# A change to a kernel

A Trainium2 kernel in raw Bass. Each change is traced through the code before it is run; then its result is given, and at the end why.

## The inputs

The reference program's inputs, by name, type and shape:

~~~text
x: float32 [2, 512, 144]
cond_1152: float32 [2, 144]
L0_cond_W_qkv: float32 [144, 432]
L0_cond_b_qkv: float32 [432]
L0_cond_W_proj: float32 [144, 144]
L0_cond_b_proj: float32 [144]
L0_cond_W_fc1: float32 [144, 576]
L0_cond_b_fc1: float32 [576]
L0_cond_W_fc2: float32 [576, 144]
L0_cond_b_fc2: float32 [144]
L0_cond_W_ada: float32 [144, 864]
L0_cond_b_ada: float32 [864]
L1_cond_Wq: float32 [144, 144]
L1_cond_Wk: float32 [144, 144]
L1_cond_Wv: float32 [144, 144]
L1_cond_Wp: float32 [144, 144]
L1_cond_bp: float32 [144]
L1_cond_W1: float32 [144, 576]
L1_cond_b1: float32 [576]
L1_cond_W2: float32 [576, 144]
L1_cond_b2: float32 [144]
L1_cond_Wa: float32 [144, 864]
L1_cond_ba: float32 [864]
~~~

## The kernel

This version passes the check below. Parts that the changes do not touch are left out, as marked.

~~~python
import concourse.bass as bass
import concourse.mybir as mybir
from contextlib import ExitStack
F32 = mybir.dt.float32
F32R = mybir.dt.float32r
BF16 = mybir.dt.bfloat16
ALU = mybir.AluOpType
ACT = mybir.ActivationFunctionType
AX = mybir.AxisListType
P = 128
B, T, C = 2, 512, 144
L = 2
H = 16
D = C // H
FF = 4 * C
NT = T // P
R = C - P
NG = 4
HG = H // NG
FW = [128, 128, 128, 128, FF - 512]
NF = len(FW)
VW = D + 1
CT = 32
SR = 96
CHUNKS = [(0, 4), (4, 11), (11, H)]
NC = len(CHUNKS)
STRIP = P // 2
SLOTS = 6
EPS = 1e-6
SCALE = float(D) ** -0.5
NEG = -1e30
GELU_C = 0.7978845608028654
GELU_A = 0.044715
MROW = SLOTS * D
KROWS = MROW + 3
SH, SC, GA = 0, 1, 2
def tiles(s):
    return ((0, NT), (0, NT // 2), (NT // 2, NT))[s]
def part_with(l, b, i):
    return i + 1 if (l, b) == (L - 1, B - 1) else 0
def head_items(l, b):
    return ([("stats", l, b, 0, 0), ("norm", l, b, 0, 0), ("hr", l, b, 0, 0), ("hT", l, b, 0, 0, 0), ("hT", l, b, 0, 1, 0)]
            + [("qk", l, b, c) for c in range(NC)] + [("v", l, b, i) for i in range(2)])
def mlp_items(l, b, s):
    items = []
    for c in range(NF + 2 - l):
        if c < NF:
            items.append(("fc1", l, b, c, s))
        if l == 0 and c >= 1 and c - 1 < NF:
            items.append(("tanh", l, b, c - 1, s))
        if c >= 2 - l:
            items.append(("gate", l, b, c - 2 + l, s))
    return items
def tail_items(l, b):
    if part_with(l, b, 0) == 0:
        return ([("aT", l, b, r, 0) for r in range(2)] + [("proj", l, b, i) for i in range(2)]
                + [("stats", l, b, 1, 0), ("norm", l, b, 1, 0), ("hr", l, b, 1, 0), ("hT", l, b, 1, 0, 0), ("hT", l, b, 1, 1, 0)]
                + mlp_items(l, b, 0) + [("fc2", l, b, i) for i in range(2)])
    items = [("aT", l, b, r, s) for s in (1, 2) for r in range(2)]
    items += [("proj", l, b, 0), ("stats", l, b, 1, 1), ("proj", l, b, 1), ("norm", l, b, 1, 1), ("hr", l, b, 1, 1), ("stats", l, b, 1, 2),
              ("hT", l, b, 1, 0, 1), ("hT", l, b, 1, 1, 1), ("norm", l, b, 1, 2), ("hr", l, b, 1, 2), ("hT", l, b, 1, 0, 2), ("hT", l, b, 1, 1, 2)]
    return items + mlp_items(l, b, 1) + mlp_items(l, b, 2) + [("fc2", l, b, i) for i in range(2)]
EARLY = ([("acol", 0, 1), ("acol", 1, 0), ("acol", 1, 1)] + [("agate", l, b) for l in range(L) for b in range(B)])
SIDE = ([("stats", 0, 0, 0, 0), ("wsplit", 0), ("acol", 0, 0)] + head_items(0, 0)[1:] + EARLY + head_items(0, 1)
        + tail_items(0, 0) + head_items(1, 0) + tail_items(0, 1) + head_items(1, 1)
        + tail_items(1, 0) + tail_items(1, 1))
WEIGHTS = ([("fcs", 0), ("stackw", 1), ("fcs", 1)] + [("gated", l, b) for l in range(L) for b in range(B)])
GROUPS = L * B * NG
BANKS = 7
UNITS = [(t, j) for t in range(NT) for j in range(HG)]
LAST = len(UNITS) - 1
def width(c):
    return 2 * D * (CHUNKS[c][1] - CHUNKS[c][0])
def column(c):
    return 2 * D * CHUNKS[c][0]
def chunks_of(g):
    h0, h1 = g % NG * HG, g % NG * HG + HG
    return [c for c, (a, z) in enumerate(CHUNKS) if a < h1 and h0 < z]
def layer(g):
    return g // (B * NG)
def keys_of(l, qt):
    return (qt + 1) * P if l else T
def first_query(l, kt):
    return kt * P if l else 0
def freed_by(item):
    kind = item[0]
    if kind in ("hT", "aT", "mT", "scores") or kind == "fc1" and item[1] == 0:
        return "ACT", item
    return "DVE", ("gate", *item[1:]) if kind == "fc1" else item
def steps():
    out = []
    def add(stream, engine, item, ns, *after):
        out.append((stream, engine, item, ns, after))
    loaded = {("acol", 0, 0): 6400, ("stats", 0, 0, 0, 0): 4800, ("wsplit", 0): 6800, ("stats", 0, 1, 0, 0): 8000,
              ("acol", 0, 1): 9000, ("acol", 1, 0): 14000, ("fcs", 0): 19000, ("stackw", 1): 34000, ("fcs", 1): 42000,
              ("gated", 0, 0): 40000, ("gated", 0, 1): 40000, ("gated", 1, 0): 50000, ("gated", 1, 1): 50000}
    norm = None
    for item in SIDE + WEIGHTS:
        kind, l, *rest = item
        b = rest[0] if rest else 0
        size = 0.5 if kind in ("stats", "norm", "hr", "hT", "aT", "fc1", "tanh", "gate") and rest[-1] else 1
        stream = "side" if item in SIDE else "weights"
# ... lines 103 to 106 left out
            add(stream, "PE", item, 980, loaded.get(item, 0))
            add(stream, "DVE", item, 550, ("PE", item))
        elif kind == "gated":
            add(stream, "POOL", item, 3800, ("DVE", ("agate", l, b)), loaded[item])
        elif kind == "v":
            add(stream, "PE", item, 640, *(("ACT", ("hT", l, b, 0, r, 0)) for r in range(2)))
            add(stream, "DVE", item, 370, ("PE", item), *([("PE", ("pv", (b + 1) * NG - 1, NT - 1))] if l else []))
        elif kind == "proj":
            add(stream, "PE", item, 980, *(("ACT", ("aT", l, b, r, part_with(l, b, rest[-1]))) for r in range(2)), ("POOL", ("gated", l, b)))
            add(stream, "DVE", item, 400, ("PE", item))
        elif kind == "fc2":
            add(stream, "PE", item, 2460, ("DVE", ("gate", l, b, NF - 1, part_with(l, b, rest[-1]))))
# ... lines 119 to 121 left out
        elif kind == "wsplit":
            add(stream, "DVE", item, 1300, loaded[item])
        elif kind == "stackw":
            add(stream, "POOL", item, 3000, loaded.get(item, 0))
        elif kind == "fcs":
            add(stream, "POOL", item, 4800, loaded.get(item, 0))
        elif kind == "stats":
            k, t0, t1 = rest[1], *tiles(rest[2])
            last = ("proj", l, b) if k else ("fc2", l - 1, b)
# ... lines 131 to 147 left out
            add("side", "ACT", item, ((560 if r else 720) * size + 60), ("PE", item), *([] if r else [("DVE", ("acol", l, k))]))
        elif kind == "qk":
            add("side", "PE", item, 1150, *(("ACT", ("hT", l, b, 0, r, 0)) for r in range(2)),
                ("POOL", ("stackw", 1)) if l else ("DVE", ("wsplit", 0)))
            add("side", "ACT", item, 520, ("PE", item))
            add("side", "DVE", item, 1800, ("ACT", item))
            c = rest[1]
# ... lines 155 to 163 left out
        elif kind == "fc1":
            c = rest[1]
            mlp = [("DVE", ("gate", *((l, 0) if b else (l - 1, 1)), c, 0))] if l or b else []
            add("side", "PE", item, 1100 * size, *(("ACT", ("hT", l, b, 1, r, rest[-1])) for r in range(2)), ("POOL", ("fcs", l)))
            add("side", "ACT", item, (430 * size + 90) * (1 if l else 2), ("PE", item), *mlp)
            if l == 0:
                add("side", "DVE", item, 540 * size + 80, ("ACT", item))
# ... lines 171 to 174 left out
    for g in range(GROUPS):
        l, b = layer(g), g // NG % B
        for u, (t, j) in enumerate(UNITS):
            w = keys_of(l, t)
            add("max", "PE", ("max", g, u), w / 2.4 + 10 + 55 * l, *(("DMA", ("rows", l, b, c)) for c in chunks_of(g)))
            add("max", "DVE", ("max", g, u), w / 0.96 + 75, ("PE", ("max", g, u | l)),
                *([("POOL", ("msplit", g - 2))] if g >= 2 else []))
        add("shift", "POOL", ("msplit", g), 1000, ("DVE", ("max", g, LAST)), *([("PE", ("mT", g - 1))] if g else []))
        add("shift", "PE", ("mT", g), 250, ("POOL", ("msplit", g)))
        add("shift", "ACT", ("mT", g), 520, ("PE", ("mT", g)))
        add("rows", "POOL", ("mT", g), 3500, ("ACT", ("mT", g)))
        for u, (kt, j) in enumerate(UNITS):
            w = T - first_query(l, kt)
            k = g * NT + kt
            add("attend", "PE", ("scores", g, u), w / 2.4 + 10 + 55 * l, ("POOL", ("mT", g)))
            add("attend", "ACT", ("scores", g, u), w / 1.2 + 80, ("PE", ("scores", g, u | l)),
                *([("PE", ("pv", (k - 2) // NT, (k - 2) % NT))] if k >= 2 else []))
            if j == HG - 1:
                add("gather", "PE", ("pv", g, kt), w * 1.67 + 100, ("ACT", ("scores", g, u)),
                    *([("ACT", ("oT", g - 1))] if g and kt == 0 else []))
        add("gather", "ACT", ("oT", g), 520, ("PE", ("pv", g, NT - 1)), *([("PE", ("o", g - 1))] if g else []))
        add("gather", "PE", ("o", g), 560, ("ACT", ("oT", g)))
        add("gather", "DVE", ("o", g), 550, ("PE", ("o", g)))
    return out
ENGINES = ("PE", "ACT", "DVE", "POOL", "SP", "DMA")
COLD = 36000
HOLD = {"attend": 4, "max": 4, "shift": 1}
OTHERS, CALM = 2, 5
HASTE = {"head": (2000, 80000, 80000, 20000), "tail": (80000, 80000, 0, 20000), "gather": (0, 0, 0, 10000), "shift": (10000, 20000, 2000, 3000), "max": (-3000, 0, 0, 0)}
HANDOVER = 160
def haste(stream, item):
    if stream == "side":
        heads = item[0] in ("stats", "norm", "hr", "hT") and item[3] == 0 or item[0] in ("qk", "v", "wsplit") or item[0] in ("acol", "agate")
        return HASTE["head" if heads else "tail"][item[1] * B + (item[2] if len(item) > 2 else 0)]
    return HASTE[stream][item[1] // NG] if stream in HASTE else 0
def plan():
    queues, cost, after, behind, inf = {}, {}, {}, {}, float("inf")
    for stream, engine, item, ns, follows in steps():
# ... lines 213 to 219 left out
    def chain_from(step):
        stack = [step]
        while stack:
            top = stack[-1]
            open_ones = [x for x in behind.get(top, []) if x not in urgency]
            if open_ones:
                stack.extend(open_ones)
            else:
                urgency[top] = cost[top] + max([urgency[x] for x in behind.get(top, [])], default=0)
                stack.pop()
# ... lines 230 to 235 left out
    bank, before, holder = {}, {}, [(None, None)] * BANKS
# ... lines 237 to 273 left out
        start, _, engine, stream, item, k = best
# ... lines 275 to 289 left out
ORDER, BANK, BEFORE, PLANNED = plan()
def ordinals(kinds):
    return {item: n for n, item in enumerate((item for item in SIDE if item[0] in kinds), 1)}
def two_block_kernel(nc, a, out):
    ctx = ExitStack()
    def sb(name, shape, dt=F32):
        return ctx.enter_context(nc.sbuf_tensor(name, shape, dt))
    def ps(name, shape):
        return ctx.enter_context(nc.psum_tensor(name, shape, F32))
    def sem(name):
        return ctx.enter_context(nc.semaphore(name))
    with ctx:
        ident = sb("ident", [P, P])
        identb = sb("identb", [P, P], BF16)
        mask_qk = sb("mask_qk", [P, P], BF16)
        mask_kq = sb("mask_kq", [P, P], BF16)
        onesb = sb("onesb", [STRIP, T], BF16)
        raw = [sb(f"raw{l}", [P, 3 * C]) for l in range(L)]
        raw_r = [sb(f"raw_r{l}", [R + 1, 3 * C]) for l in range(L)]
        w_s = [sb(f"w_s{l}", [SR, 3 * C], F32R) for l in range(L)]
        w_r = [sb(f"w_r{l}", [R + 1, 3 * C]) for l in range(L)]
        w_qk = [sb(f"w_qk{l}", [P, 2 * C]) for l in range(L)]
        w_fc1 = [sb(f"w_fc1{l}", [P, FF]) for l in range(L)]
        raw_f = [sb(f"raw_f{l}", [R + 1, FF]) for l in range(L)]
        w_fc1_s = [sb(f"w_fc1_s{l}", [SR, FF], F32R) for l in range(L)]
        w_proj = [sb(f"w_proj{l}", [P, C]) for l in range(L)]
        w_proj_r = [sb(f"w_proj_r{l}", [R + 1, C]) for l in range(L)]
        w_fc2 = [sb(f"w_fc2{l}", [P, NF, C]) for l in range(L)]
        g_proj = [[sb(f"g_proj{l}{b}", [P, C]) for b in range(B)] for l in range(L)]
        g_proj_r = [[sb(f"g_proj_r{l}{b}", [R + 1, C]) for b in range(B)] for l in range(L)]
# ... lines 320 to 329 left out
        X = [sb(f"X{b}", [P, NT, C]) for b in range(B)]
# ... lines 331 to 338 left out
        hT = sb("hT", [P, T])
        hT_s = sb("hT_s", [SR, T], F32R)
        parts = sb("parts", [P, NC, 3, T], BF16)
        rest = sb("rest", [P, T])
        QS = [sb(f"QS{b}", [P, H // 2, T], BF16) for b in range(B)]
        KS = [sb(f"KS{b}", [P, H // 2, T], BF16) for b in range(B)]
        V = [sb(f"V{b}", [P, NT, H, VW]) for b in range(B)]
        probs = sb("probs", [P, 2, HG, T])
        negm = sb("negm", [P, 2, NT, HG])
        mrest = sb("mrest", [P, NT, HG])
        msp = sb("msp", [P, NT, 2, 3, 2], BF16)
        mT = sb("mT", [3 * HG, 2, T], BF16)
        OT = sb("OT", [P, T])
        rden = sb("rden", [P, NT, HG])
        at = [sb(f"at{b}", [P, NT, C]) for b in range(B)]
        aT = sb("aT", [P, T])
        aT_r = sb("aT_r", [CT, T])
        xh = sb("xh", [P, NF, T])
        U = sb("U", [P, NF, T])
        PB = [ps(f"PB{k}", [P, T]) for k in range(BANKS)]
        OB = ps("OB", [P, T])
        def bank_of(item):
            return PB[BANK[item]][:, :]
        scratch = [[[nc.dram_tensor(f"qk_parts{l}{b}{c}", [2, SLOTS, D, CHUNKS[c][1] - CHUNKS[c][0], T], BF16, kind="Internal").ap()
# ... lines 363 to 366 left out
        qkv_in = [sem(f"qkv_in{l}") for l in range(L)]
        qkv_r_in = [sem(f"qkv_r_in{l}") for l in range(L)]
        proj_in = [sem(f"proj_in{l}") for l in range(L)]
        fc1_in = [sem(f"fc1_in{l}") for l in range(L)]
        consts = sem("consts")
# ... lines 372 to 376 left out
        wide_ready = sem("wide_ready")
        compact = [sem(f"compact{l}") for l in range(L)]
        w_s_zero = sem("w_s_zero")
        ones_filled = sem("ones_filled")
        ones_in = sem("ones_in")
        parts_out = [sem(f"parts_out{c}") for c in range(NC)]
        stacked = [[sem(f"stacked{p}{c}") for c in range(NC)] for p in range(L * B)]
        m_in = [sem(f"m_in{i}") for i in range(2)]
        wide_main = sem("wide_main")
        fc_stack = [sem(f"fc_stack{l}") for l in range(L)]
        gated = sem("gated")
        outputs_filled = sem("outputs_filled")
        filled_late = sem("filled_late")
# ... lines 390 to 393 left out
        bank_full = [sem(f"bank_full{k}") for k in range(BANKS)]
        bank_free = [sem(f"bank_free{k}") for k in range(BANKS)]
        high_ready = sem("high_ready")
        parts_ready = sem("parts_ready")
        msplit_ready = sem("msplit_ready")
        pv_done = sem("pv_done")
        o_ready = sem("o_ready")
        u_ready = sem("u_ready")
        t_ready = sem("t_ready")
# ... lines 403 to 408 left out
        STATS = ordinals(("stats",))
        NORM = ordinals(("norm",))
        HRN = ordinals(("hr",))
        QKN = ordinals(("qk",))
        GATE = ordinals(("gate",))
        GELU_U = {i: n for n, i in enumerate((i for i in SIDE if i[0] == "fc1" and i[1] == 0), 1)}
        def full(eng, item):
            eng.wait_ge(bank_full[BANK[item]], nth[item])
        def released(eng, item):
            eng.wait_ge(bank_free[BANK[item]], nth[item])
        def attended(eng, g, kt):
            eng.wait_ge(pv_done, g * NT + kt + 1)
        def tokens(s):
            t0, t1 = tiles(s)
            return slice(t0 * P, t1 * P)
        def before(l, b):
            return (l, 0) if b else (l - 1, 1)
        def lb(g):
            return g // (B * NG), g // NG % B, g % NG * HG
        def strip(h, n):
            return slice(STRIP * (h % 2), STRIP * (h % 2) + n)
        def permuted(w, c):
            return w[:, column(c):column(c) + width(c)].rearrange("p (s d h) -> p s d h", s=2, d=D)
        def natural(w, c):
            h0, h1 = CHUNKS[c]
            return w[:, 0:2 * C].rearrange("p (s h d) -> p s d h", s=2, d=D)[:, :, :, h0:h1]
        block = ctx.enter_context(nc.Block())
        row = lambda v: v.rearrange("(a n) -> a n", a=1)
        ada = [("L0_cond_W_ada", "L0_cond_b_ada"), ("L1_cond_Wa", "L1_cond_ba")]
        @block.sync
        def _(sp):
            def load_ada(l, k, n=1):
                w, bias = (a[name] for name in ada[l])
                cols = slice(k * 3 * C, (k + n) * 3 * C)
                sp.dma_start(w_ada[l][:, cols], w[0:P, cols]).then_inc(ada_in[l][k], 16)
                sp.dma_start(w_ada_r[l][0:R, cols], w[P:C, cols]).then_inc(ada_in[l][k], 16)
                sp.dma_start(w_ada_r[l][R:R + 1, cols], row(bias)[:, cols]).then_inc(ada_in[l][k], 16)
# ... lines 446 to 454 left out
            def load_fc1(l):
                w1, b1 = (a[n] for n in names[l][2:4])
                sp.dma_start(w_fc1[l][:, :], w1[0:P, :]).then_inc(fc1_in[l], 16)
                sp.dma_start(raw_f[l][1:R + 1], w1[P:C, :]).then_inc(fc1_in[l], 16)
                sp.dma_start(raw_f[l][0:1], row(b1)).then_inc(fc1_in[l], 16)
            def load_out(l):
                wp, bp, _, _, w2, b2 = (a[n] for n in names[l])
                sp.dma_start(w_proj[l][:, :], wp[0:P, :]).then_inc(proj_in[l], 16)
                sp.dma_start(w_proj_r[l][0:R], wp[P:C, :]).then_inc(proj_in[l], 16)
                sp.dma_start(w_proj_r[l][R:R + 1], row(bp)).then_inc(proj_in[l], 16)
                sp.dma_start(w_fc2[l][:, 0:4, :], w2[0:4 * P, :].rearrange("(c p) n -> p c n", p=P)).then_inc(proj_in[l], 16)
                sp.dma_start(w_fc2[l][0:FW[4], 4, :], w2[4 * P:FF, :]).then_inc(proj_in[l], 16)
                sp.dma_start(w_fc2[l][FW[4]:FW[4] + 1, 4, :], row(b2)).then_inc(proj_in[l], 16)
            def load_second_qkv():
                for s, name in enumerate(("L1_cond_Wq", "L1_cond_Wk", "L1_cond_Wv")):
                    sp.dma_start(raw[1][:, s * C:(s + 1) * C], a[name][0:P, :]).then_inc(qkv_in[1], 16)
                    sp.dma_start(raw_r[1][1:R + 1, s * C:(s + 1) * C], a[name][P:C, :]).then_inc(qkv_r_in[1], 16)
            load_fc1(0)
            sp.wait_ge(ones_filled, 1)
            for b in range(B):
                for q in range(2):
                    sp.dma_start(KS[b][STRIP * q + MROW:STRIP * q + KROWS, :, :],
                                 onesb[0:3, None, :].to_broadcast([3, H // 2, T])).then_inc(ones_in, 16)
            for item in ORDER["SP"]:
                kind, l, b, i = item
                if kind == "parts":
                    sp.wait_ge(parts_ready, QKN[("qk", l, b, i)])
                    n = width(i) // 2
                    for w, runs in enumerate((((0, 3, 1, 0), (0, 2, 1, 3), (0, 1, 1, 5)),
                                              ((0, 1, 3, 0), (1, 1, 2, 3), (2, 1, 1, 5)))):
                        for s, many, times, slot in runs:
# ... lines 486 to 488 left out
                            dst = scratch[l][b][i][w, slot:slot + many * times].rearrange("s d h t -> (d h) s t")
                            sp.dma_start(dst, src).then_inc(parts_out[i], 16)
                    continue
                if kind == "rows":
# ... lines 493 to 509 left out
                sp.dma_start(out[b, 2 * i * P:2 * (i + 1) * P, :].rearrange("(t p) c -> p t c", p=P),
                             X[b][:, 2 * i:2 * i + 2, :]).then_inc(stored, 16)
            sp.wait_ge(stored, 16 * 2 * B)
        @block.gpsimd
        def _(pool):
            chain = [0]
            def link(ins):
                chain[0] += 1
                ins.then_inc(pool_step, 1)
                pool.wait_ge(pool_step, chain[0])
            link(nc.gpsimd.memset(ident[:, :], 0.0))
            nc.gpsimd.affine_select(out=ident[:, :], in_=ident[:, :], compare_op=ALU.not_equal, fill=1.0,
                                    base=0, pattern=[[-1, P]], channel_multiplier=1).then_inc(consts, 1)
            nc.gpsimd.memset(half[:, :], -0.5).then_inc(consts, 1)
            pool.wait_ge(consts, 2)
            nc.gpsimd.memset(w_s[0][:, :].bitcast(F32), 0.0).then_inc(w_s_zero, 1)
            nc.gpsimd.memset(onesb[0:3, :], 1.0).then_inc(ones_filled, 1)
            nc.gpsimd.memset(identb[:, :], 0.0)
            nc.gpsimd.memset(mask_qk[:, :], 0.0)
            link(nc.gpsimd.memset(mask_kq[:, :], 0.0))
            nc.gpsimd.affine_select(out=identb[:, :], in_=identb[:, :], compare_op=ALU.not_equal, fill=1.0,
                                    base=0, pattern=[[-1, P]], channel_multiplier=1)
            nc.gpsimd.affine_select(out=mask_qk[:, :], in_=mask_qk[:, :], compare_op=ALU.is_ge, fill=NEG,
                                    base=0, pattern=[[-1, P]], channel_multiplier=1)
            nc.gpsimd.affine_select(out=mask_kq[:, :], in_=mask_kq[:, :], compare_op=ALU.is_ge, fill=NEG,
                                    base=0, pattern=[[1, P]], channel_multiplier=-1).then_inc(consts, 1)
            def split_rows(whole, w):
                n = R + 1
                for k in range(2):
                    ins = nc.gpsimd.tensor_copy(w[32 * k:32 * k + n, :], whole)
                link(ins)
                return nc.gpsimd.tensor_tensor(w[64:64 + n, :], whole, w[0:n, :].bitcast(F32), ALU.subtract)
            def gate_weights(l, b):
                released(pool, ("agate", l, b))
                pool.wait_ge(proj_in[l], 16 * 6)
                g = gates[l][b]
                nc.gpsimd.tensor_tensor(g_proj[l][b][:, :], w_proj[l][:, :], g[:, 0, :], ALU.mult)
                nc.gpsimd.tensor_tensor(g_proj_r[l][b][:, :], w_proj_r[l][:, :], g[0:R + 1, 0, :], ALU.mult)
                for c in range(NF):
                    w = FW[c] + (c == NF - 1)
                    last = nc.gpsimd.tensor_tensor(g_fc2[l][b][0:w, c, :], w_fc2[l][0:w, c, :], g[0:w, 1, :], ALU.mult)
                last.then_inc(gated, 1)
            for item in ORDER["POOL"]:
                kind, *args = item
                if kind == "stats":
                    l, b, k, s = args
                    t0, t1 = tiles(s)
                    pool.wait_ge(stats_ready, STATS[item])
                    nc.gpsimd.tensor_tensor(rstd[:, t0:t1], veps[:, t0:t1], half[:, t0:t1], ALU.pow).then_inc(rstd_ready, 1)
                elif kind == "stackw":
                    nc.gpsimd.memset(raw_r[1][0:1, :], 0.0)
                    link(nc.gpsimd.memset(w_s[1][:, :].bitcast(F32), 0.0))
                    pool.wait_ge(qkv_r_in[1], 16 * 3)
                    pool.wait_ge(qkv_in[1], 16 * 3)
                    for c in range(NC):
                        nc.gpsimd.tensor_copy(permuted(w_qk[1], c), natural(raw[1], c))
                        nc.gpsimd.tensor_copy(permuted(w_r[1], c), natural(raw_r[1], c))
                    link(nc.gpsimd.tensor_copy(w_r[1][:, 2 * C:3 * C], raw_r[1][:, 2 * C:3 * C]))
                    split_rows(w_r[1][:, :], w_s[1]).then_inc(compact[1], 1)
                    pool.wait_ge(compact[1], 1)
                elif kind == "fcs":
                    l, = args
                    pool.wait_ge(fc1_in[l], 48)
                    link(nc.gpsimd.memset(w_fc1_s[l][:, :].bitcast(F32), 0.0))
                    if l == 0:
                        nc.gpsimd.memset(U[64:SR, NF - 1, :], 2.0).then_inc(filled_late, 1)
                    split_rows(raw_f[l][:, :], w_fc1_s[l]).then_inc(fc_stack[l], 1)
                    pool.wait_ge(fc_stack[l], 1)
                elif kind == "gated":
                    gate_weights(*args)
                elif kind == "msplit":
                    g, = args
                    released(pool, ("max", g, LAST))
                    if g:
                        full(pool, ("mT", g - 1))
                    m = negm[:, g % 2, :, :]
                    part = lambda s: msp[:, :, :, s, :].rearrange("p t q i -> p t i q")
                    shape = lambda v: v.rearrange("p t (i q) -> p t i q", q=2)
                    link(nc.gpsimd.tensor_copy(part(0), shape(m)))
                    link(nc.gpsimd.tensor_tensor(shape(mrest[:, :, :]), shape(m), part(0), ALU.subtract))
                    link(nc.gpsimd.tensor_copy(part(1), shape(mrest[:, :, :])))
                    nc.gpsimd.tensor_tensor(part(2), shape(mrest[:, :, :]), part(1), ALU.subtract).then_inc(msplit_ready, 1)
                elif kind == "mT":
                    g, = args
                    l, b, h = lb(g)
                    released(pool, item)
                    for q in range(2):
                        pool.dma_start(QS[b][STRIP * q + MROW:STRIP * q + KROWS, h // 2:h // 2 + 2, :],
                                       mT[6 * q:6 * q + 6, g % 2, :]).then_inc(m_in[g % 2], 16)
        @block.scalar
        def _(act):
# ... lines 601 to 684 left out
        def _(dve):
            chain = [0]
            def link(ins):
                chain[0] += 1
                ins.then_inc(dve_step, 1)
                dve.wait_ge(dve_step, chain[0])
# ... lines 691 to 707 left out
            def fill_outputs():
                for b in range(B):
                    nc.vector.memset(V[b][:, :, :, D:VW], 1.0)
                nc.vector.memset(OB[:, :], 0.0)
                nc.vector.memset(aT_r[:, :], 1.0).then_inc(outputs_filled, 1)
            normed_so_far = None
            for item in ORDER["DVE"]:
# ... lines 715 to 798 left out
                elif kind == "v":
# ... lines 800 to 803 left out
                    nc.vector.tensor_copy(V[b][:, 2 * i:2 * i + 2, :, 0:D],
                                          bank[:, 0:2 * C].rearrange("p (t h d) -> p t h d", t=2, h=H)
                                          ).then_inc(bank_free[BANK[item]], 1)
                elif kind == "max":
                    g, u = args
                    qt, j = UNITS[u]
                    full(dve, item)
                    if g >= 2 and u == 0:
                        dve.wait_ge(msplit_ready, g - 1)
                    nc.vector.tensor_reduce(negm[:, g % 2, qt, j:j + 1], bank[:, 0:keys_of(layer(g), qt)], AX.X, ALU.max,
                                            negate=True).then_inc(bank_free[BANK[item]], 1)
                elif kind == "o":
                    g, = args
                    l, b, h = lb(g)
# ... lines 818 to 822 left out
                    nc.vector.tensor_tensor(at[b][:, :, h * D:(h + HG) * D].rearrange("p t (j d) -> p t j d", j=HG),
                                            o[:, :, :, 0:D], rden[:, :, :, None].to_broadcast([P, NT, HG, D]),
                                            ALU.mult).then_inc(bank_free[BANK[item]], 1)
                elif kind in ("proj", "fc2"):
                    l, b, i = args
# ... lines 828 to 850 left out
        def _(pe):
            pe.wait_ge(consts, 1)
            for item in ORDER["PE"]:
# ... lines 854 to 907 left out
                elif kind == "v":
                    l, b, i = args
                    for t in range(2):
# ... lines 911 to 913 left out
                        ins = nc.tensor.matmul(o, hT_s[:, tok], w_s[l][:, 2 * C:3 * C], start=False, stop=True)
                    ins.then_inc(filled_bank, 1)
                elif kind == "max":
                    g, u = args
                    l, b, h = lb(g)
                    qt, j = UNITS[u]
                    if u == 0:
                        for c in chunks_of(g):
                            pe.wait_ge(stacked[l * B + b][c], 16 * 4)
                        if l:
                            pe.wait_ge(consts, 3)
                    w = keys_of(l, qt)
                    rows, i = strip(h + j, MROW), (h + j) // 2
                    ins = nc.tensor.matmul(bank[:, 0:w], QS[b][rows, i, qt * P:(qt + 1) * P], KS[b][rows, i, 0:w],
                                           start=True, stop=(l == 0))
                    if l == 0:
                        ins.then_inc(filled_bank, 1)
                    elif u % 2:
                        for x in (u - 1, u):
                            ins = nc.tensor.matmul(bank_of(("max", g, x))[:, w - P:w], identb[:, :], mask_qk[:, :],
                                                   start=False, stop=True)
                            ins.then_inc(bank_full[BANK[("max", g, x)]], 1)
                elif kind == "mT":
                    g, = args
                    l, b, h = lb(g)
                    pe.wait_ge(msplit_ready, g + 1)
                    if g == 0:
                        pe.wait_ge(consts, 3)
                    for t in range(NT):
                        ins = nc.tensor.transpose(bank.bitcast(BF16)[0:3 * HG, t * P:(t + 1) * P],
                                                  msp[:, t, :, :, :].rearrange("p q s i -> p (q s i)"), identb[:, :])
                    ins.then_inc(filled_bank, 1)
                elif kind == "scores":
                    g, u = args
                    l, b, h = lb(g)
                    kt, j = UNITS[u]
                    if u == 0:
                        pe.wait_ge(m_in[g % 2], 32 * (g // 2 + 1))
                        if g % NG == 0:
                            pe.wait_ge(ones_in, 16 * 4)
                    q0 = first_query(l, kt)
                    rows, i = strip(h + j, KROWS), (h + j) // 2
                    ins = nc.tensor.matmul(bank[:, q0:T], KS[b][rows, i, kt * P:(kt + 1) * P], QS[b][rows, i, q0:T],
                                           start=True, stop=(l == 0))
                    if l == 0:
                        ins.then_inc(filled_bank, 1)
                    elif u % 2:
                        for x in (u - 1, u):
                            ins = nc.tensor.matmul(bank_of(("scores", g, x))[:, q0:q0 + P], identb[:, :], mask_kq[:, :],
                                                   start=False, stop=True)
                            ins.then_inc(bank_full[BANK[("scores", g, x)]], 1)
                elif kind == "pv":
                    g, kt = args
                    l, b, h = lb(g)
                    released(pe, ("scores", g, UNITS.index((kt, HG - 1))))
                    if kt == 0 and g:
                        pe.wait_ge(o_ready, g)
                    if g == 0 and kt == 0:
# ... lines 972 to 1026 left out
def kernel(**inputs):
# ... lines 1028 to 1032 left out
    for name, value in inputs.items():
        v = np.ascontiguousarray(np.asarray(value).T if name == "cond_1152" else value)
        arrays["in_" + name] = v
        aps[name] = nc.dram_tensor("in_" + name, v.shape, mybir.dt.from_np(v.dtype), kind="ExternalInput").ap()
    out = nc.dram_tensor("out", (B, T, C), F32, kind="ExternalOutput").ap()
# ... lines 1038 to 1041 left out
~~~

## The check

Each version is built for the chip and then run in the instruction-level simulator with its race detector on. The run must end, and the outputs must be finite and agree with the reference within bounds. A version can fail by a data race, a semaphore race, a deadlock, NaN or inf, wrong values, a read of memory that it has not written, or a refusal by the build. The simulator fills memory that was never written with NaN and refuses most reads of bytes that still belong to an earlier tile.

## Change 1, to the kernel above

~~~diff
--- before.py
+++ after.py
@@ -60,11 +60,14 @@
     items += [("proj", l, b, 0), ("stats", l, b, 1, 1), ("proj", l, b, 1), ("norm", l, b, 1, 1), ("hr", l, b, 1, 1), ("stats", l, b, 1, 2),
               ("hT", l, b, 1, 0, 1), ("hT", l, b, 1, 1, 1), ("norm", l, b, 1, 2), ("hr", l, b, 1, 2), ("hT", l, b, 1, 0, 2), ("hT", l, b, 1, 1, 2)]
     return items + mlp_items(l, b, 1) + mlp_items(l, b, 2) + [("fc2", l, b, i) for i in range(2)]
-EARLY = ([("acol", 0, 1), ("acol", 1, 0), ("acol", 1, 1)] + [("agate", l, b) for l in range(L) for b in range(B)])
+EARLY = [("acol", 0, 1), ("acol", 1, 0), ("acol", 1, 1)]
 SIDE = ([("stats", 0, 0, 0, 0), ("wsplit", 0), ("acol", 0, 0)] + head_items(0, 0)[1:] + EARLY + head_items(0, 1)
         + tail_items(0, 0) + head_items(1, 0) + tail_items(0, 1) + head_items(1, 1)
         + tail_items(1, 0) + tail_items(1, 1))
-WEIGHTS = ([("fcs", 0), ("stackw", 1), ("fcs", 1)] + [("gated", l, b) for l in range(L) for b in range(B)])
+WEIGHTS = ([("fcs", 0, n) for n in range(2)] + [("agate", 0, 0)] + [("gated", 0, 0, n) for n in range(3)]
+           + [("stackw", 1, n) for n in range(3)] + [("agate", 0, 1)] + [("gated", 0, 1, n) for n in range(3)]
+           + [("fcs", 1, n) for n in range(2)]
+           + [("agate", 1, 0)] + [("gated", 1, 0, n) for n in range(3)] + [("agate", 1, 1)] + [("gated", 1, 1, n) for n in range(3)])
 GROUPS = L * B * NG
 BANKS = 7
 UNITS = [(t, j) for t in range(NT) for j in range(HG)]
@@ -92,9 +95,10 @@
     def add(stream, engine, item, ns, *after):
         out.append((stream, engine, item, ns, after))
     loaded = {("acol", 0, 0): 6400, ("stats", 0, 0, 0, 0): 4800, ("wsplit", 0): 6800, ("stats", 0, 1, 0, 0): 8000,
-              ("acol", 0, 1): 9000, ("acol", 1, 0): 14000, ("fcs", 0): 19000, ("stackw", 1): 34000, ("fcs", 1): 42000,
+              ("acol", 0, 1): 9000, ("acol", 1, 0): 14000, ("fcs", 0): 11000, ("stackw", 1): 46000, ("fcs", 1): 50000,
               ("gated", 0, 0): 40000, ("gated", 0, 1): 40000, ("gated", 1, 0): 50000, ("gated", 1, 1): 50000}
     norm = None
+    loaded.update({("agate", 0, 0): 44000, ("agate", 0, 1): 60000})
     for item in SIDE + WEIGHTS:
         kind, l, *rest = item
         b = rest[0] if rest else 0
@@ -107,12 +111,12 @@
             add(stream, "PE", item, 980, loaded.get(item, 0))
             add(stream, "DVE", item, 550, ("PE", item))
         elif kind == "gated":
-            add(stream, "POOL", item, 3800, ("DVE", ("agate", l, b)), loaded[item])
+            add(stream, "POOL", item, (1000, 1350, 900)[rest[1]], ("DVE", ("agate", l, b)), loaded[item[:3]])
         elif kind == "v":
             add(stream, "PE", item, 640, *(("ACT", ("hT", l, b, 0, r, 0)) for r in range(2)))
             add(stream, "DVE", item, 370, ("PE", item), *([("PE", ("pv", (b + 1) * NG - 1, NT - 1))] if l else []))
         elif kind == "proj":
-            add(stream, "PE", item, 980, *(("ACT", ("aT", l, b, r, part_with(l, b, rest[-1]))) for r in range(2)), ("POOL", ("gated", l, b)))
+            add(stream, "PE", item, 980, *(("ACT", ("aT", l, b, r, part_with(l, b, rest[-1]))) for r in range(2)), ("POOL", ("gated", l, b, 2)))
             add(stream, "DVE", item, 400, ("PE", item))
         elif kind == "fc2":
             add(stream, "PE", item, 2460, ("DVE", ("gate", l, b, NF - 1, part_with(l, b, rest[-1]))))
@@ -122,9 +126,9 @@
         elif kind == "wsplit":
             add(stream, "DVE", item, 1300, loaded[item])
         elif kind == "stackw":
-            add(stream, "POOL", item, 3000, loaded.get(item, 0))
+            add(stream, "POOL", item, (1100, 1150, 2300)[rest[0]], loaded[item[:2]])
         elif kind == "fcs":
-            add(stream, "POOL", item, 4800, loaded.get(item, 0))
+            add(stream, "POOL", item, (2400, 1450)[rest[0]], loaded[item[:2]])
         elif kind == "stats":
             k, t0, t1 = rest[1], *tiles(rest[2])
             last = ("proj", l, b) if k else ("fc2", l - 1, b)
@@ -148,7 +152,7 @@
             add("side", "ACT", item, ((560 if r else 720) * size + 60), ("PE", item), *([] if r else [("DVE", ("acol", l, k))]))
         elif kind == "qk":
             add("side", "PE", item, 1150, *(("ACT", ("hT", l, b, 0, r, 0)) for r in range(2)),
-                ("POOL", ("stackw", 1)) if l else ("DVE", ("wsplit", 0)))
+                ("POOL", ("stackw", 1, 2)) if l else ("DVE", ("wsplit", 0)))
             add("side", "ACT", item, 520, ("PE", item))
             add("side", "DVE", item, 1800, ("ACT", item))
             c = rest[1]
@@ -164,7 +168,7 @@
         elif kind == "fc1":
             c = rest[1]
             mlp = [("DVE", ("gate", *((l, 0) if b else (l - 1, 1)), c, 0))] if l or b else []
-            add("side", "PE", item, 1100 * size, *(("ACT", ("hT", l, b, 1, r, rest[-1])) for r in range(2)), ("POOL", ("fcs", l)))
+            add("side", "PE", item, 1100 * size, *(("ACT", ("hT", l, b, 1, r, rest[-1])) for r in range(2)), ("POOL", ("fcs", l, 1)))
             add("side", "ACT", item, (430 * size + 90) * (1 if l else 2), ("PE", item), *mlp)
             if l == 0:
                 add("side", "DVE", item, 540 * size + 80, ("ACT", item))
@@ -176,21 +180,24 @@
         l, b = layer(g), g // NG % B
         for u, (t, j) in enumerate(UNITS):
             w = keys_of(l, t)
-            add("max", "PE", ("max", g, u), w / 2.4 + 10 + 55 * l, *(("DMA", ("rows", l, b, c)) for c in chunks_of(g)))
-            add("max", "DVE", ("max", g, u), w / 0.96 + 75, ("PE", ("max", g, u | l)),
+            add("max", "PE", ("max", g, u), w / 2.4 + 10, *(("DMA", ("rows", l, b, c)) for c in chunks_of(g)))
+            add("max", "DVE", ("max", g, u), w / 0.96 + 75, ("PE", ("max", g, u)),
                 *([("POOL", ("msplit", g - 2))] if g >= 2 else []))
         add("shift", "POOL", ("msplit", g), 1000, ("DVE", ("max", g, LAST)), *([("PE", ("mT", g - 1))] if g else []))
         add("shift", "PE", ("mT", g), 250, ("POOL", ("msplit", g)))
         add("shift", "ACT", ("mT", g), 520, ("PE", ("mT", g)))
-        add("rows", "POOL", ("mT", g), 3500, ("ACT", ("mT", g)))
+        add("rows", "POOL", ("mT", g), 1250, ("ACT", ("mT", g)))
+        add("shifted", "DMA", ("mT", g), 2200, ("POOL", ("mT", g)))
         for u, (kt, j) in enumerate(UNITS):
             w = T - first_query(l, kt)
             k = g * NT + kt
-            add("attend", "PE", ("scores", g, u), w / 2.4 + 10 + 55 * l, ("POOL", ("mT", g)))
-            add("attend", "ACT", ("scores", g, u), w / 1.2 + 80, ("PE", ("scores", g, u | l)),
+            add("attend", "PE", ("scores", g, u), w / 2.4 + 10, ("DMA", ("mT", g)))
+            add("attend", "ACT", ("scores", g, u), w / 1.2 + 80, ("PE", ("scores", g, u)),
                 *([("PE", ("pv", (k - 2) // NT, (k - 2) % NT))] if k >= 2 else []))
             if j == HG - 1:
-                add("gather", "PE", ("pv", g, kt), w * 1.67 + 100, ("ACT", ("scores", g, u)),
+                if l:
+                    add("cut", "POOL", ("cut", g, kt), 1000, ("ACT", ("scores", g, u)))
+                add("gather", "PE", ("pv", g, kt), w * 1.67 + 100, ("POOL", ("cut", g, kt)) if l else ("ACT", ("scores", g, u)),
                     *([("ACT", ("oT", g - 1))] if g and kt == 0 else []))
         add("gather", "ACT", ("oT", g), 520, ("PE", ("pv", g, NT - 1)), *([("PE", ("o", g - 1))] if g else []))
         add("gather", "PE", ("o", g), 560, ("ACT", ("oT", g)))
@@ -200,7 +207,7 @@
 COLD = 36000
 HOLD = {"attend": 4, "max": 4, "shift": 1}
 OTHERS, CALM = 2, 5
-HASTE = {"head": (2000, 80000, 80000, 20000), "tail": (80000, 80000, 0, 20000), "gather": (0, 0, 0, 10000), "shift": (10000, 20000, 2000, 3000), "max": (-3000, 0, 0, 0)}
+HASTE = {"head": (2000, 80000, 80000, 20000), "tail": (80000, 80000, 0, 20000), "gather": (0, 0, 0, 10000), "shift": (30000, 30000, 30000, 30000), "max": (-3000, 0, 0, 0)}
 HANDOVER = 160
 def haste(stream, item):
     if stream == "side":
@@ -301,9 +308,8 @@
     with ctx:
         ident = sb("ident", [P, P])
         identb = sb("identb", [P, P], BF16)
-        mask_qk = sb("mask_qk", [P, P], BF16)
-        mask_kq = sb("mask_kq", [P, P], BF16)
-        onesb = sb("onesb", [STRIP, T], BF16)
+        mask_qk = sb("mask_qk", [P, T])
+        minusb = sb("minusb", [STRIP, T], BF16)
         raw = [sb(f"raw{l}", [P, 3 * C]) for l in range(L)]
         raw_r = [sb(f"raw_r{l}", [R + 1, 3 * C]) for l in range(L)]
         w_s = [sb(f"w_s{l}", [SR, 3 * C], F32R) for l in range(L)]
@@ -344,7 +350,7 @@
         KS = [sb(f"KS{b}", [P, H // 2, T], BF16) for b in range(B)]
         V = [sb(f"V{b}", [P, NT, H, VW]) for b in range(B)]
         probs = sb("probs", [P, 2, HG, T])
-        negm = sb("negm", [P, 2, NT, HG])
+        top = sb("top", [P, 2, NT, HG])
         mrest = sb("mrest", [P, NT, HG])
         msp = sb("msp", [P, NT, 2, 3, 2], BF16)
         mT = sb("mT", [3 * HG, 2, T], BF16)
@@ -377,8 +383,8 @@
         wide_ready = sem("wide_ready")
         compact = [sem(f"compact{l}") for l in range(L)]
         w_s_zero = sem("w_s_zero")
-        ones_filled = sem("ones_filled")
-        ones_in = sem("ones_in")
+        minus_filled = sem("minus_filled")
+        minus_in = sem("minus_in")
         parts_out = [sem(f"parts_out{c}") for c in range(NC)]
         stacked = [[sem(f"stacked{p}{c}") for c in range(NC)] for p in range(L * B)]
         m_in = [sem(f"m_in{i}") for i in range(2)]
@@ -396,6 +402,7 @@
         high_ready = sem("high_ready")
         parts_ready = sem("parts_ready")
         msplit_ready = sem("msplit_ready")
+        cut_done = sem("cut_done")
         pv_done = sem("pv_done")
         o_ready = sem("o_ready")
         u_ready = sem("u_ready")
@@ -470,11 +477,11 @@
                     sp.dma_start(raw[1][:, s * C:(s + 1) * C], a[name][0:P, :]).then_inc(qkv_in[1], 16)
                     sp.dma_start(raw_r[1][1:R + 1, s * C:(s + 1) * C], a[name][P:C, :]).then_inc(qkv_r_in[1], 16)
             load_fc1(0)
-            sp.wait_ge(ones_filled, 1)
+            sp.wait_ge(minus_filled, 1)
             for b in range(B):
                 for q in range(2):
                     sp.dma_start(KS[b][STRIP * q + MROW:STRIP * q + KROWS, :, :],
-                                 onesb[0:3, None, :].to_broadcast([3, H // 2, T])).then_inc(ones_in, 16)
+                                 minusb[0:3, None, :].to_broadcast([3, H // 2, T])).then_inc(minus_in, 16)
             for item in ORDER["SP"]:
                 kind, l, b, i = item
                 if kind == "parts":
@@ -523,32 +530,34 @@
             nc.gpsimd.memset(half[:, :], -0.5).then_inc(consts, 1)
             pool.wait_ge(consts, 2)
             nc.gpsimd.memset(w_s[0][:, :].bitcast(F32), 0.0).then_inc(w_s_zero, 1)
-            nc.gpsimd.memset(onesb[0:3, :], 1.0).then_inc(ones_filled, 1)
+            nc.gpsimd.memset(minusb[0:3, :], -1.0).then_inc(minus_filled, 1)
             nc.gpsimd.memset(identb[:, :], 0.0)
-            nc.gpsimd.memset(mask_qk[:, :], 0.0)
-            link(nc.gpsimd.memset(mask_kq[:, :], 0.0))
+            link(nc.gpsimd.memset(mask_qk[:, :], 0.0))
             nc.gpsimd.affine_select(out=identb[:, :], in_=identb[:, :], compare_op=ALU.not_equal, fill=1.0,
                                     base=0, pattern=[[-1, P]], channel_multiplier=1)
-            nc.gpsimd.affine_select(out=mask_qk[:, :], in_=mask_qk[:, :], compare_op=ALU.is_ge, fill=NEG,
-                                    base=0, pattern=[[-1, P]], channel_multiplier=1)
-            nc.gpsimd.affine_select(out=mask_kq[:, :], in_=mask_kq[:, :], compare_op=ALU.is_ge, fill=NEG,
-                                    base=0, pattern=[[1, P]], channel_multiplier=-1).then_inc(consts, 1)
-            def split_rows(whole, w):
-                n = R + 1
-                for k in range(2):
-                    ins = nc.gpsimd.tensor_copy(w[32 * k:32 * k + n, :], whole)
-                link(ins)
-                return nc.gpsimd.tensor_tensor(w[64:64 + n, :], whole, w[0:n, :].bitcast(F32), ALU.subtract)
-            def gate_weights(l, b):
-                released(pool, ("agate", l, b))
-                pool.wait_ge(proj_in[l], 16 * 6)
+            nc.gpsimd.affine_select(out=mask_qk[:, T - P:T], in_=mask_qk[:, T - P:T], compare_op=ALU.is_ge, fill=NEG,
+                                    base=0, pattern=[[-1, P]], channel_multiplier=1).then_inc(consts, 1)
+            def split_rows(whole, w, n):
+                rows = R + 1
+                if n == 0:
+                    for k in range(2):
+                        ins = nc.gpsimd.tensor_copy(w[32 * k:32 * k + rows, :], whole)
+                else:
+                    ins = nc.gpsimd.tensor_tensor(w[64:64 + rows, :], whole, w[0:rows, :].bitcast(F32), ALU.subtract)
+                return ins
+            def gate_weights(l, b, n):
+                if n == 0:
+                    released(pool, ("agate", l, b))
+                    pool.wait_ge(proj_in[l], 16 * 6)
                 g = gates[l][b]
-                nc.gpsimd.tensor_tensor(g_proj[l][b][:, :], w_proj[l][:, :], g[:, 0, :], ALU.mult)
-                nc.gpsimd.tensor_tensor(g_proj_r[l][b][:, :], w_proj_r[l][:, :], g[0:R + 1, 0, :], ALU.mult)
-                for c in range(NF):
+                if n == 0:
+                    nc.gpsimd.tensor_tensor(g_proj[l][b][:, :], w_proj[l][:, :], g[:, 0, :], ALU.mult)
+                    nc.gpsimd.tensor_tensor(g_proj_r[l][b][:, :], w_proj_r[l][:, :], g[0:R + 1, 0, :], ALU.mult)
+                for c in ((), range(3), range(3, NF))[n]:
                     w = FW[c] + (c == NF - 1)
                     last = nc.gpsimd.tensor_tensor(g_fc2[l][b][0:w, c, :], w_fc2[l][0:w, c, :], g[0:w, 1, :], ALU.mult)
-                last.then_inc(gated, 1)
+                if n == 2:
+                    last.then_inc(gated, 1)
             for item in ORDER["POOL"]:
                 kind, *args = item
                 if kind == "stats":
@@ -557,24 +566,40 @@
                     pool.wait_ge(stats_ready, STATS[item])
                     nc.gpsimd.tensor_tensor(rstd[:, t0:t1], veps[:, t0:t1], half[:, t0:t1], ALU.pow).then_inc(rstd_ready, 1)
                 elif kind == "stackw":
-                    nc.gpsimd.memset(raw_r[1][0:1, :], 0.0)
-                    link(nc.gpsimd.memset(w_s[1][:, :].bitcast(F32), 0.0))
-                    pool.wait_ge(qkv_r_in[1], 16 * 3)
-                    pool.wait_ge(qkv_in[1], 16 * 3)
-                    for c in range(NC):
-                        nc.gpsimd.tensor_copy(permuted(w_qk[1], c), natural(raw[1], c))
-                        nc.gpsimd.tensor_copy(permuted(w_r[1], c), natural(raw_r[1], c))
-                    link(nc.gpsimd.tensor_copy(w_r[1][:, 2 * C:3 * C], raw_r[1][:, 2 * C:3 * C]))
-                    split_rows(w_r[1][:, :], w_s[1]).then_inc(compact[1], 1)
-                    pool.wait_ge(compact[1], 1)
+                    l, n = args
+                    if n == 0:
+                        nc.gpsimd.memset(raw_r[1][0:1, :], 0.0)
+                        link(nc.gpsimd.memset(w_s[1][:, :].bitcast(F32), 0.0))
+                        pool.wait_ge(qkv_in[1], 16 * 3)
+                        for c in range(NC):
+                            nc.gpsimd.tensor_copy(permuted(w_qk[1], c), natural(raw[1], c))
+                    elif n == 1:
+                        pool.wait_ge(qkv_r_in[1], 16 * 3)
+                        for c in range(NC):
+                            nc.gpsimd.tensor_copy(permuted(w_r[1], c), natural(raw_r[1], c))
+                        link(nc.gpsimd.tensor_copy(w_r[1][:, 2 * C:3 * C], raw_r[1][:, 2 * C:3 * C]))
+                    else:
+                        link(split_rows(w_r[1][:, :], w_s[1], 0))
+                        split_rows(w_r[1][:, :], w_s[1], 1).then_inc(compact[1], 1)
+                        pool.wait_ge(compact[1], 1)
                 elif kind == "fcs":
-                    l, = args
-                    pool.wait_ge(fc1_in[l], 48)
-                    link(nc.gpsimd.memset(w_fc1_s[l][:, :].bitcast(F32), 0.0))
-                    if l == 0:
-                        nc.gpsimd.memset(U[64:SR, NF - 1, :], 2.0).then_inc(filled_late, 1)
-                    split_rows(raw_f[l][:, :], w_fc1_s[l]).then_inc(fc_stack[l], 1)
-                    pool.wait_ge(fc_stack[l], 1)
+                    l, n = args
+                    if n == 0:
+                        pool.wait_ge(fc1_in[l], 48)
+                        link(nc.gpsimd.memset(w_fc1_s[l][:, :].bitcast(F32), 0.0))
+                        if l == 0:
+                            nc.gpsimd.memset(U[64:SR, NF - 1, :], 2.0).then_inc(filled_late, 1)
+                        link(split_rows(raw_f[l][:, :], w_fc1_s[l], 0))
+                    else:
+                        split_rows(raw_f[l][:, :], w_fc1_s[l], 1).then_inc(fc_stack[l], 1)
+                        pool.wait_ge(fc_stack[l], 1)
+                elif kind == "cut":
+                    g, kt = args
+                    released(pool, ("scores", g, UNITS.index((kt, HG - 1))))
+                    q0 = first_query(1, kt)
+                    p = probs[:, kt % 2, :, q0:q0 + P]
+                    nc.gpsimd.affine_select(out=p, in_=p, compare_op=ALU.is_ge, fill=0.0, base=0,
+                                            pattern=[[0, HG], [1, P]], channel_multiplier=-1).then_inc(cut_done, 1)
                 elif kind == "gated":
                     gate_weights(*args)
                 elif kind == "msplit":
@@ -582,7 +607,7 @@
                     released(pool, ("max", g, LAST))
                     if g:
                         full(pool, ("mT", g - 1))
-                    m = negm[:, g % 2, :, :]
+                    m = top[:, g % 2, :, :]
                     part = lambda s: msp[:, :, :, s, :].rearrange("p t q i -> p t i q")
                     shape = lambda v: v.rearrange("p t (i q) -> p t i q", q=2)
                     link(nc.gpsimd.tensor_copy(part(0), shape(m)))
@@ -810,8 +835,15 @@
                     full(dve, item)
                     if g >= 2 and u == 0:
                         dve.wait_ge(msplit_ready, g - 1)
-                    nc.vector.tensor_reduce(negm[:, g % 2, qt, j:j + 1], bank[:, 0:keys_of(layer(g), qt)], AX.X, ALU.max,
-                                            negate=True).then_inc(bank_free[BANK[item]], 1)
+                    if g == B * NG and u == 0:
+                        dve.wait_ge(consts, 3)
+                    w, m = keys_of(layer(g), qt), top[:, g % 2, qt, j:j + 1]
+                    if layer(g):
+                        ins = nc.vector.tensor_tensor_reduce(bank[:, 0:w], bank[:, 0:w], mask_qk[:, T - w:T], 1.0, NEG,
+                                                             ALU.add, ALU.max, m)
+                    else:
+                        ins = nc.vector.tensor_reduce(m, bank[:, 0:w], AX.X, ALU.max)
+                    ins.then_inc(bank_free[BANK[item]], 1)
                 elif kind == "o":
                     g, = args
                     l, b, h = lb(g)
@@ -920,19 +952,11 @@
                     if u == 0:
                         for c in chunks_of(g):
                             pe.wait_ge(stacked[l * B + b][c], 16 * 4)
-                        if l:
-                            pe.wait_ge(consts, 3)
                     w = keys_of(l, qt)
                     rows, i = strip(h + j, MROW), (h + j) // 2
                     ins = nc.tensor.matmul(bank[:, 0:w], QS[b][rows, i, qt * P:(qt + 1) * P], KS[b][rows, i, 0:w],
-                                           start=True, stop=(l == 0))
-                    if l == 0:
-                        ins.then_inc(filled_bank, 1)
-                    elif u % 2:
-                        for x in (u - 1, u):
-                            ins = nc.tensor.matmul(bank_of(("max", g, x))[:, w - P:w], identb[:, :], mask_qk[:, :],
-                                                   start=False, stop=True)
-                            ins.then_inc(bank_full[BANK[("max", g, x)]], 1)
+                                           start=True, stop=True)
+                    ins.then_inc(filled_bank, 1)
                 elif kind == "mT":
                     g, = args
                     l, b, h = lb(g)
@@ -950,22 +974,19 @@
                     if u == 0:
                         pe.wait_ge(m_in[g % 2], 32 * (g // 2 + 1))
                         if g % NG == 0:
-                            pe.wait_ge(ones_in, 16 * 4)
+                            pe.wait_ge(minus_in, 16 * 4)
                     q0 = first_query(l, kt)
                     rows, i = strip(h + j, KROWS), (h + j) // 2
                     ins = nc.tensor.matmul(bank[:, q0:T], KS[b][rows, i, kt * P:(kt + 1) * P], QS[b][rows, i, q0:T],
-                                           start=True, stop=(l == 0))
-                    if l == 0:
-                        ins.then_inc(filled_bank, 1)
-                    elif u % 2:
-                        for x in (u - 1, u):
-                            ins = nc.tensor.matmul(bank_of(("scores", g, x))[:, q0:q0 + P], identb[:, :], mask_kq[:, :],
-                                                   start=False, stop=True)
-                            ins.then_inc(bank_full[BANK[("scores", g, x)]], 1)
+                                           start=True, stop=True)
+                    ins.then_inc(filled_bank, 1)
                 elif kind == "pv":
                     g, kt = args
                     l, b, h = lb(g)
-                    released(pe, ("scores", g, UNITS.index((kt, HG - 1))))
+                    if l:
+                        pe.wait_ge(cut_done, (g - B * NG) * NT + kt + 1)
+                    else:
+                        released(pe, ("scores", g, UNITS.index((kt, HG - 1))))
                     if kt == 0 and g:
                         pe.wait_ge(o_ready, g)
                     if g == 0 and kt == 0:
~~~

### Trace

1. Inventory in diff order.
 - `EARLY`/`WEIGHTS`: agate items move to the weights stream; fcs splits into 2 parts, stackw into 3, gated into 3.
 - `loaded`, costs, dependency keys: `("gated", l, b, 2)`, `("stackw", 1, 2)`, `("fcs", l, 1)`.
 - Layer-1 max and scores lose the paired `u | l` dependency. A DMA step `("mT", g)` and a POOL step `("cut", g, kt)` appear, and `HASTE` changes.
 - `mask_qk` becomes fp32 [128, 512], `mask_kq` goes, `onesb` becomes `minusb`, `negm` becomes `top`.
 - Semaphores: `minus_filled`, `minus_in`, `cut_done`.
 - Pool: const setup, `split_rows`, `gate_weights`, stackw, fcs and cut bodies.
 - DVE: max reduces with the mask in layer 1. PE: mask matmuls go, and pv waits on `cut_done`.

2. Item keys. `loaded[item[:3]]` for `("gated",0,0,1)` gives key `("gated",0,0)`, present; (0,1), (1,0) and (1,1) are too. `loaded[item[:2]]` for `("stackw",1,2)` and `("fcs",0,1)` also hits. `(…)[rest[1]]` for gated has `rest=[b,n]`, and stackw uses `rest[0]=n`, in 0..2. Every printed consumer names the last part. plan and steps are partly left out, so how banks are assigned to agate in the new stream is not visible. The printed `ordinals` calls use stats, norm, hr, qk, gate and fc1 only, so moving agate out of `SIDE` shifts none of those counts.

3. Gated. n=0 waits `released(agate)` and `proj_in[l] >= 96` (6 DMAs x 16), then writes g_proj and g_proj_r. n=1 covers c=0,1,2 and n=2 covers c=3,4. `last` is bound in n=1 and n=2 and used only in n=2. For n=0 the loop over `()` is empty. `gated` therefore still rises once per (l,b), after all parts on the same queue. Could parts 1 and 2 run before the gates exist? The stream puts n=0 first, and its wait covers them.

4. Stackw. n=0: the row-0 memset of raw_r, a linked zero of w_s[1], `qkv_in >= 48`, then copies into w_qk. n=1: `qkv_r_in >= 48`, copies, link on the last copy. n=2: two copies to partitions 0 and 32, link, subtract into 64, `compact[1]`. The subtract reads w_s rows 0:17 from the k=0 copy, which is on the same cores and is followed by the linked k=1 copy. The partition 64 output reads `whole` at partitions 0:17, which other cores wrote; n=1's link waits for that. The w_qk copies have no own increment, but later Pool instructions are waited on, each core working through its share in order, so `compact` comes after them.

5. Fcs. n=0 waits 48, zeros w_fc1_s, fills U for l=0, then links the copies. The n=1 subtract increments `fc_stack[l]` once. A different Pool item may run between the halves; it touches neither buffer. `pool_step` counting stays in `link`, so its values match emission order.

6. Constants. `consts` gets 1 (ident), 1 (half), 1 (mask select) = 3. Is identb complete at 3? Its select precedes the mask select on every core, and the mask instruction completes only when all cores have finished. Both memsets precede `link`, the mask one being the linked last. `wait_ge(consts, 3)` remains at mT g=0 for identb; the two removed waits guarded mask matmuls that no longer exist.

7. Signs. Old: KS rows 1, QS rows -max. New: KS rows -1 and `top` = +max without `negate`, so the product is -max. Rows MROW..KROWS are 48+3·… by D=9: MROW=54, KROWS=57, and strip rows 54..56 and 118..120 are filled by four DMAs; `minus_in` reaches 64 = `16 * 4`. The max matmul uses only 54 rows, so the -1 rows never enter it. All printed `negm` uses are renamed.

8. Layer-1 max. qt=0: w=128, mask columns 384:512, the triangle. qt=1: w=256, columns 256:512, zeros then triangle. qt=3: w=512, all. The triangle keeps p-x>=0, key <= query, aligned with the last key block. Operands: one PSUM input, one SBUF input starting at partition 0, and fp32 output into PSUM; the Trainium skill's PSUM page allows one PSUM tensor input and 4-byte writes. The in-place write stays in the bank that `full` granted, and `bank_free` comes from this instruction, so PE does not write early. Seed NEG with max, and -1e30 plus a score, are finite. DVE waits `consts >= 3` at g=8, u=0, the first mask read. Positional order (scale 1.0, scalar NEG, add, max, accumulator) is a builder signature that no line confirms.

9. Bank counts. Layer 1 formerly signalled through the second matmul; now each item makes one `filled_bank` increment. One increment per item still, so `nth` agrees. The first matmul has start=True and its whole width is written before the read.

10. Cut. Trips: g=8, kt=0 needs `released` of unit 3, then selects on probs[:,0,:,0:128]; the signal is 1 and pv waits (8-8)*4+0+1=1. g=11, kt=1: pv waits 14, the 14th cut. g=15, kt=3: 32, slot 1, columns 384:512. Pattern [0,4],[1,128] with multiplier -1 gives x-p>=0, the condition of the former mask_kq. Heads j=0..2 were written earlier by ACT, a strict FIFO, so unit 3's release covers them. pv lost `released`, but `cut_done` follows Pool's wait on it. WAR: ACT's slot reuse depends in the plan on pv k-2, which follows cut k-2; the ACT lines are left out, but that path was not edited.

11. Could exp overflow before the cut? Future keys are no longer at -1e30, so exp(s - max over past keys) can exceed 1. Selection replaces the value, so even a large one leaves the product. fp32 exp needs a gap near 88 to overflow; scores of normalised rows with SCALE 1/3 are expected far below that.

12. Deadlock. Is each new wait in the plan? The cut's wait on ACT scores is, pv's on POOL cut is, and scores follow the DMA of mT, itself after POOL mT. Weights parts wait on loads whose SP positions are partly hidden. Pool performs cut before later msplit or mT only as the plan simulates, so the orders share one feasible timeline. `("DMA", ("mT", g))` emits no SP item, as its engine is DMA.

13. Space. mask_qk adds 2048-256 bytes and mask_kq returns 256: +1536. The visible and inferable buffers come to about 180 KiB; the full total cannot be formed with allocations left out.

14. Weighing. No printed line yields a fault. The riskiest new access is Pool's in-place rewrite of probs between ACT and pv; `released(pool, ...)` and `cut_done` close it. Residual risks are the reduce's signature and semantics, exp range, and the hidden plan's handling of the new streams. A pass is forecast.

Verdict before the run: it passes the check (chance of passing: 77 in 100).

### Result

The version passed the check. It also gave the right result on a Trainium2 chip.

## Why change 1 passed

A near version failed with a data race:

~~~text
RaceCondition: Single-core race (core 0)
WRITE(masked) without proper synchronization with prior op WRITE(masked) which is DVE instruction #309, but this WRITE is only synchronized with DVE instructions through #308.
Prior Instruction I-2246 : DVE TENSOR_TENSOR_REDUCE_ADD_MAX wait:S[consts]>=3 out=[dt.float32@masked_set:[[512, 128], [1, 128]], dt.float32@top_set:[[32, 128], [1, 1]]] in=[dt.float32@PB1_set:[[512, 128], [1, 128]], dt.float32@mask_qk_set+384:[[512, 128], [1, 128]], -1000000000000000000000000000000, 1] isa_opcode=174 verify=True op_name=TENSOR_TENSOR_REDUCE_ADD_MAX rd1_en=True subdim=0 shape=CustomDveShape.TTSS imm2=0.0 row=1 perf_max=0 stateful=False 
[cut]
~~~

From that version to this one:

~~~diff
--- before.py
+++ after.py
@@ -311,5 +311,4 @@
         mask_qk = sb("mask_qk", [P, T])
         minusb = sb("minusb", [STRIP, T], BF16)
-        masked = sb("masked", [P, T])
         raw = [sb(f"raw{l}", [P, 3 * C]) for l in range(L)]
         raw_r = [sb(f"raw_r{l}", [R + 1, 3 * C]) for l in range(L)]
@@ -841,5 +840,5 @@
                     w, m = keys_of(layer(g), qt), top[:, g % 2, qt, j:j + 1]
                     if layer(g):
-                        ins = nc.vector.tensor_tensor_reduce(masked[:, 0:w], bank[:, 0:w], mask_qk[:, T - w:T], 1.0, NEG,
+                        ins = nc.vector.tensor_tensor_reduce(bank[:, 0:w], bank[:, 0:w], mask_qk[:, T - w:T], 1.0, NEG,
                                                              ALU.add, ALU.max, m)
                     else:
~~~

Each layer-1 `max` now writes a full [128, w] result as well as its maximum, so the place that could most easily break is where that result lands. In this version it lands in `bank[:, 0:w]`, the item's own bank. DVE enters it after `full(dve, item)` and gives it up by this instruction's `bank_free` increment. The next writer of that bank is a later item's matmul on PE, and the DVE write after that waits on the new `bank_full`. Two reduces on one bank are therefore ordered through PE. The PE-side release wait lies in left-out lines, so that half is likely.

The near version wrote `masked[:, 0:w]`, one buffer for every unit. Nothing ordered one reduce after the one before it. The message names both writes as `masked`, the earlier being DVE instruction #309, I-2246, with synchronization only through #308. The later instruction is cut off; likely it is the next layer-1 reduce. The rule that decides is the message's: a second DVE write to the same bytes needs synchronization with the first, even on one engine. The near version on a chip: not run.

The in-place form is legal by the PSUM page: one PSUM tensor input, the mask in SBUF, and a 4-byte output.

The trace in hindsight. Step 8 decided it: the in-place write stays in the bank that `full` granted, and `bank_free` comes from that same instruction. Step 2 is false in "The printed `ordinals` calls use" ... "and fc1": they use stats, norm, hr, qk and gate; fc1 is counted by `GELU_U`'s own enumeration. Step 4 is false in "which other cores wrote": `w_r[1]` was written from start 0, so cores 0 and 1 wrote its 17 rows and read them. Step 6 is false in "the two removed waits": the diff removes one `pe.wait_ge(consts, 3)`, in `max`; `scores` had none. Step 7 is false in "48+3·…": MROW is 6 x 9 = 54. The result settles the reduce's argument order, the exp range on the test's inputs, the space and the plan's freedom from deadlock. Steps 2, 10, 12 and 13 leaned on left-out lines; step 11's score size was a guess.

To carry over. When a reduction gains a full-size output, check where successive instructions on the same engine put it: one shared scratch buffer needs a wait between writes, while a per-item bank can use the handover it already has.
